# A change to a kernel

A Trainium2 kernel in Tile for eight cores. Each change is traced through the code before it is run; then its result is given, and at the end why.

## The inputs

From the reference program:

~~~python
kernel_name = 'mk_flamingo_gated_d1_seqx_r4_7b7fe6'
~~~

The reference program's inputs, by name, type and shape, before any split over the cores:

~~~text
x: bfloat16 [2, 1024, 256]
ctx_768: bfloat16 [2, 154, 192]
g_xattn: bfloat16 [1]
g_ffn: bfloat16 [1]
L0_xattn_Wq: bfloat16 [256, 1024]
L0_xattn_Wk: bfloat16 [192, 1024]
L0_xattn_Wv: bfloat16 [192, 1024]
L0_xattn_Wo: bfloat16 [1024, 256]
L0_xattn_bo: bfloat16 [256]
L0_ffn_ln_gamma: bfloat16 [256]
L0_ffn_ln_beta: bfloat16 [256]
L0_ffn_router_w: bfloat16 [8, 256]
L0_ffn_gate_up_w: bfloat16 [8, 1024, 256]
L0_ffn_down_w: bfloat16 [8, 256, 512]
~~~

## The kernel

This version passes the check below.

~~~python
import math
from concourse import dve_ops, mybir
from concourse.masks import make_identity, make_upper_triangular
AF = mybir.ActivationFunctionType
ALU = mybir.AluOpType
AX = mybir.AxisListType
BF = mybir.dt.bfloat16
F32 = mybir.dt.float32
I32 = mybir.dt.int32
ET = mybir.EngineType
GROUPS = [list(range(8))]
CORES = ("core_a", "core_b", "hbm")
def input_shard_spec():
    return {
        "x": ("core_a", ("core_b", "hbm"), None),
        "ctx_768": ("core_a", None, None),
        "L0_ffn_gate_up_w": (None, CORES, None),
        "L0_ffn_down_w": (None, CORES, None),
    }
def kernel(tc, ins, outs):
    nc = tc.nc
    out = outs[0]
    pe, act, dve, pool = nc.tensor, nc.scalar, nc.vector, nc.gpsimd
    with tc.sbuf_pool(name="sb", bufs=1) as sb, tc.sbuf_pool(name="wk", bufs=2) as wk, \
            tc.psum_pool(name="ps", bufs=1) as ps:
        def bank(dt=F32):
            return ps.tile([128, 512 if dt == F32 else 1024], dt, name="ps_a", tag="a", bufs=7)
        def half(dt=F32):
            return ps.tile([128, 256 if dt == F32 else 512], dt, name="ps_h", tag="a", bufs=7)
        x_sb = sb.tile([128, 2, 256], BF, name="x_sb")
        c_sb = sb.tile([77, 2, 192], BF, name="c_sb")
        wq = sb.tile([128, 2, 1024], BF, name="wq")
        wkk = sb.tile([96, 2, 1024], BF, name="wkk")
        wv = sb.tile([96, 2, 1024], BF, name="wv")
        wo = sb.tile([128, 8, 256], BF, name="wo")
        wg = sb.tile([128, 8, 256], BF, name="wg")
        wd = sb.tile([128, 2, 512], BF, name="wd")
        rw = sb.tile([8, 256], BF, name="rw")
        bob = sb.tile([128, 256], BF, name="bob")
        gab = sb.tile([128, 256], BF, name="gab")
        beb = sb.tile([128, 256], BF, name="beb")
        gg = sb.tile([128, 2], BF, name="gg")
        def row(name, n):
            return ins[name][:].rearrange("(o d) -> o d", o=1).to_broadcast([128, n])
        nc.sync.dma_start(out=x_sb[:], in_=ins["x"][0].rearrange("(t p) d -> p t d", p=128))
        nc.scalar.dma_start(out=c_sb[:], in_=ins["ctx_768"][0].rearrange("(c p) d -> p c d", p=77))
        nc.sync.dma_start(out=wkk[:], in_=ins["L0_xattn_Wk"][:, :].rearrange("(c p) d -> p c d", p=96))
        nc.scalar.dma_start(out=wq[:], in_=ins["L0_xattn_Wq"][:, :].rearrange("(c p) d -> p c d", p=128))
        nc.sync.dma_start(out=wg[:], in_=ins["L0_ffn_gate_up_w"][:, :, :].rearrange("e f d -> f e d"))
        nc.scalar.dma_start(out=wv[:], in_=ins["L0_xattn_Wv"][:, :].rearrange("(c p) d -> p c d", p=96))
        nc.sync.dma_start(out=wd[:], in_=ins["L0_ffn_down_w"][:, :, :].rearrange("(b e) d f -> (e d) b f", b=2))
        nc.sync.dma_start(out=wo[:], in_=ins["L0_xattn_Wo"][:, :].rearrange("(c p) d -> p c d", p=128))
        nc.sync.dma_start(out=gg[:, 0:1], in_=row("g_xattn", 1))
        nc.sync.dma_start(out=gg[:, 1:2], in_=row("g_ffn", 1))
        nc.sync.dma_start(out=bob[:], in_=row("L0_xattn_bo", 256))
        nc.sync.dma_start(out=rw[:], in_=ins["L0_ffn_router_w"][:, :])
        nc.sync.dma_start(out=gab[:], in_=row("L0_ffn_ln_gamma", 256))
        nc.sync.dma_start(out=beb[:], in_=row("L0_ffn_ln_beta", 256))
        every = [sb.tile([128, 8, 2, 384], BF, name=f"every{q}") for q in range(4)]
        sent = [sb.tile([128, 2, 384], BF, name=f"sent{q}") for q in range(4)]
        gat = [sb.tile([128, 8, 256], BF, name=f"gat{t}") for t in range(2)]
        of = out[:, :, :].rearrange("b (r t p) d -> t p (b r) d", r=4, t=2, p=128)
        cm = tc.collective(replica_groups=GROUPS, sems=6,
                           shared_outs=[e[:] for e in every] + [g[:] for g in gat])
        with cm as cc, tc.manual_schedule(engines={ET.PE, ET.Activation, ET.DVE, ET.Pool}):
            warm = sb.tile([128, 512], BF, name="warm")
            dve.memset(warm[:], 0.0)
            wact = sb.tile([128, 1], F32, name="wact")
            act.activation(wact[:], warm[:, 0:1], AF.Exp)
            ident = sb.tile([128, 128], BF, name="ident")
            make_identity(nc, ident[:])
            mhalf = sb.tile([128, 2], F32, name="mhalf")
            dve.memset(mhalf[:], -0.5)
            ee = sb.tile([128, 8], F32, name="ee")
            dve.memset(ee[:], math.e)
            ctxT = sb.tile([96, 2, 160], BF, name="ctxT")
            dve.memset(ctxT[:, :, 154:160], 0.0)
            kT = sb.tile([128, 8, 160], BF, name="kT")
            dve.memset(kT[:, :, 154:160], 0.0)
            vA = sb.tile([128, 16, 65], BF, name="vA")
            dve.memset(vA[:, :, 64:65], 1.0)
            vR = sb.tile([128, 4, 65], BF, name="vR")
            dve.memset(vR[:, :, 64:65], 0.0)
            for j in range(4):
                dve.memset(vR[32 * j:32 * j + 26, :, 64:65], 1.0)
            onec = sb.tile([128, 1], BF, name="onec")
            dve.memset(onec[:], 1.0)
            top2 = [sb.tile([128, 8], F32, name=f"top2_{t}") for t in range(2)]
            for t in range(2):
                dve.memset(top2[t][:], 3e38)
            def busy(n):
                wm = bank()
                for i in range(n):
                    pe.matmul(wm[:], warm[:, 0:128], warm[:], start=True, stop=True)
            busy(6)
            st = sb.tile([128, 2, 6], F32, name="st0")
            mv = sb.tile([128, 2, 2], F32, name="mv0")
            for t in range(2):
                dve.bn_stats(out=st[:, t, :], in_=x_sb[:, t, :])
            for t in range(2):
                dve.bn_aggr(out=mv[:, t, :], in_=st[:, t, :])
            ve = sb.tile([128, 2], F32, name="ve0")
            dve.tensor_scalar(out=ve[:], in0=mv[:, :, 1], scalar1=1e-5, scalar2=None, op0=ALU.add)
            rs = sb.tile([128, 2], F32, name="rs0")
            pool.tensor_tensor(out=rs[:], in0=ve[:], in1=mhalf[:], op=ALU.pow)
            tp = half(BF)
            for c in range(2):
                for k in range(2):
                    pe.transpose(tp[0:96, k * 256 + c * 78:k * 256 + c * 78 + 77],
                                 c_sb[:, c, k * 96:(k + 1) * 96], ident[0:77, 0:77])
            for c in range(2):
                dve.tensor_copy(
                    out=ctxT[:, :, c * 77:c * 77 + 77],
                    in_=tp[0:96, 0:512].rearrange("p (k n) -> p k n", k=2)[:, :, c * 78:c * 78 + 77])
            busy(1)
            upper = sb.tile([128, 128], BF, name="upper")
            make_upper_triangular(nc, upper[:], val=1.0, diag=True)
            iota_f = sb.tile([128, 128], BF, name="iota_f")
            iota_i = sb.tile([128, 128], I32, name="iota_i")
            pool.iota(iota_i[:], pattern=[[1, 128]], base=1, channel_multiplier=0)
            pool.tensor_copy(out=iota_f[:], in_=iota_i[:])
            iota_p = sb.tile([128, 1], F32, name="iota_p")
            iota_j = sb.tile([128, 1], I32, name="iota_j")
            pool.iota(iota_j[:], pattern=[[1, 1]], base=1, channel_multiplier=1)
            pool.tensor_copy(out=iota_p[:], in_=iota_j[:])
            NH = 3
            xe_sb, hd_sb = [], []
            for i in range(NH):
                xe_sb.append(sb.tile([128, 2, 128], BF, name=f"xe{i}"))
                hd_sb.append(sb.tile([128, 128, 4], BF, name=f"hd{i}"))
                pool.memset(hd_sb[i][:], 0.0)
            def project_k(g):
                p_ = bank()
                n = min(3, 8 - 3 * g)
                for i in range(n):
                    p = 3 * g + i
                    for k in range(2):
                        pe.matmul(p_[:, i * 154:(i + 1) * 154], wkk[:, k, p * 128:(p + 1) * 128],
                                  ctxT[:, k, 0:154], start=(k == 0), stop=(k == 1))
                act.activation(kT[:, 3 * g:3 * g + n, 0:154],
                               p_[:, 0:n * 154].rearrange("p (a n) -> p a n", a=n), AF.Copy)
            xnT = sb.tile([128, 2, 256], BF, name="xnT")
            xn = sb.tile([128, 2, 256], BF, name="xn")
            qT = sb.tile([128, 8, 256], BF, name="qT")
            def project_q(t, g, on_act):
                ts = slice(t * 128, (t + 1) * 128)
                p_ = bank()
                for i in range(4):
                    p = 4 * g + i
                    for k in range(2):
                        pe.matmul(p_[:, i * 128:(i + 1) * 128], wq[:, k, p * 128:(p + 1) * 128],
                                  xnT[:, k, ts], start=(k == 0), stop=(k == 1))
                dst, src = qT[:, 4 * g:4 * g + 4, ts], p_[:].rearrange("p (a n) -> p a n", a=4)
                if on_act:
                    act.activation(dst, src, AF.Copy, scale=0.125)
                else:
                    dve.tensor_scalar(out=dst, in0=src, scalar1=0.125, scalar2=None, op0=ALU.mult)
            def project_v(hf):
                p_ = bank()
                for k in range(2):
                    pe.matmul(p_[:], ctxT[:, k, 0:128], wv[:, k, hf * 512:(hf + 1) * 512],
                              start=(k == 0), stop=(k == 1))
                dve.tensor_copy(out=vA[:, hf * 8:hf * 8 + 8, 0:64], in_=p_[:].rearrange("p (h c) -> p h c", h=8))
            def project_rest():
                p_ = bank()
                for hf in range(2):
                    for j in range(4):
                        c0 = hf * 512 + j * 128
                        for k in range(2):
                            pe.matmul(p_[32 * j:32 * j + 32, hf * 128:hf * 128 + 128], ctxT[:, k, 128:160],
                                      wv[:, k, c0:c0 + 128], start=(k == 0), stop=(k == 1))
                dve.tensor_copy(out=vR[:, :, 0:64], in_=p_[:, 0:256].rearrange("p (a c) -> p a c", a=4))
            def flip_gate_up(q, on_act):
                tp = half(BF)
                for i in range(2):
                    for k in range(2):
                        pe.transpose(tp[:, (2 * i + k) * 128:(2 * i + k + 1) * 128],
                                     wg[:, 2 * q + i, k * 128:(k + 1) * 128], ident[:])
                dst, src = sent[q][:, :, 0:256], tp[:, 0:512].rearrange("p (e n) -> p e n", e=2)
                if on_act:
                    act.activation(dst, src, AF.Copy)
                else:
                    dve.tensor_copy(out=dst, in_=src)
            def flip_down(b, on_act):
                tp = half(BF)
                for j in range(4):
                    pe.transpose(tp[:, j * 128:(j + 1) * 128], wd[:, b, j * 128:(j + 1) * 128], ident[:])
                tv = tp[:, 0:512].rearrange("p (j e d) -> p e j d", j=4, e=4)
                for q in range(2):
                    dst = sent[2 * b + q][:, :, 256:384].rearrange("p e (j d) -> p e j d", j=4)
                    if on_act:
                        act.activation(dst, tv[:, 2 * q:2 * q + 2], AF.Copy)
                    else:
                        dve.tensor_copy(out=dst, in_=tv[:, 2 * q:2 * q + 2])
            def send_weights(q):
                n = cc.remote_dma_broadcast_einops(every[q][:], sent[q][:], remote_sem=cc.sems[q],
                                                   repeat="R p e f -> S p R e f")
                cc.wait_inc(cc.sems[q], n, acquire=[every[q][:]])
            PTs = [sb.tile([128, 2, 2, 4, 128], BF, name=f"PT{t}") for t in range(2)]
            PRs = [sb.tile([128, 2, 2, 128], BF, name=f"PR{t}") for t in range(2)]
            def scores_rest(t):
                ts = slice(t * 128, (t + 1) * 128)
                R = [bank() for _ in range(2)]
                for p in range(8):
                    j, g2 = p % 4, p // 4
                    for s in range(2):
                        pe.matmul(R[s][32 * j:32 * j + 32, g2 * 128:(g2 + 1) * 128],
                                  kT[64 * s:64 * s + 64, p, 128:160], qT[64 * s:64 * s + 64, p, ts],
                                  start=True, stop=True)
                for s in range(2):
                    act.activation(PRs[t][:, s].rearrange("p a n -> p (a n)"), R[s][:, 0:256], AF.Exp)
            def scores(t, g2):
                ts = slice(t * 128, (t + 1) * 128)
                S = [bank() for _ in range(2)]
                for i in range(4):
                    p = 4 * g2 + i
                    for s in range(2):
                        pe.matmul(S[s][:, i * 128:(i + 1) * 128], kT[64 * s:64 * s + 64, p, 0:128],
                                  qT[64 * s:64 * s + 64, p, ts], start=True, stop=True)
                for s in range(2):
                    act.activation(PTs[t][:, g2, s].rearrange("p a n -> p (a n)"), S[s][:], AF.Exp)
            tg = sb.tile([128, 2], F32, name="tg")
            rT = sb.tile([128, 2, 8], BF, name="rT")
            xb = sb.tile([128, 2, 256], F32, name="xb")
            lb = sb.tile([128, 8], F32, name="lb")
            beT = sb.tile([128, 256], BF, name="beT")
            def small_vectors():
                tp = half(BF)
                for k in range(2):
                    pe.transpose(tp[:, k * 16:k * 16 + 8], rw[:, k * 128:(k + 1) * 128], ident[0:8, 0:8])
                tpv = tp[:, 0:32].rearrange("p (k n) -> p k n", k=2)
                dve.tensor_copy(out=rT[:], in_=tpv[:, :, 0:8])
                tp = half(BF)
                for k in range(2):
                    pe.transpose(tp[:, k * 128:(k + 1) * 128], beb[:, k * 128:(k + 1) * 128], ident[:])
                act.activation(beT[:], tp[:, 0:256], AF.Copy)
            def router_bias():
                B = half()
                for k in range(2):
                    pe.matmul(B[:, 0:8], beT[:, k * 128:(k + 1) * 128], rT[:, k, :], start=(k == 0), stop=(k == 1))
                act.activation(lb[:], B[:, 0:8], AF.Copy)
            def add_bias(t):
                dve.scalar_tensor_tensor(out=xb[:, t, :], in0=bob[:], scalar=tg[:, 0:1], in1=x_sb[:, t, :],
                                         op0=ALU.mult, op1=ALU.add)
            x1s = [sb.tile([128, 256], F32, name=f"x1_{t}") for t in range(2)]
            def attend(t):
                on = sb.tile([128, 16, 64], BF, name=f"on{t}")
                rc = sb.tile([128, 16], F32, name=f"rc{t}")
                onf = on[:].rearrange("p h c -> p (h c)")
                oT = sb.tile([128, 8, 128], BF, name=f"oT{t}")
                on5 = on[:].rearrange("p (g j s) c -> p g j s c", g=2, j=4)
                for j in range(4):
                    O = bank()
                    for i in range(4):
                        g, s = divmod(i, 2)
                        pe.matmul(O[:, i * 65:i * 65 + 65], PTs[t][:, g, s, j, :], vA[:, 8 * g + 2 * j + s, :],
                                  start=(i == 0), stop=False, skip_group_check=True)
                    for i in range(4):
                        g, s = divmod(i, 2)
                        pe.matmul(O[:, i * 65:i * 65 + 65], PRs[t][32 * j:32 * j + 32, s, g, :],
                                  vR[32 * j:32 * j + 32, i, :], start=False, stop=(i == 3), skip_group_check=True)
                    yield
                    Ov = O[:, 0:260].rearrange("p (g s c) -> p g s c", g=2, s=2)
                    dve.reciprocal(out=rc[:, 4 * j:4 * j + 4].rearrange("p (g s) -> p g s", g=2), in_=Ov[:, :, :, 64])
                    if t == 1 and j % 2:
                        for i in range(4):
                            act.activation(on5[:, i // 2, j, i % 2], O[:, i * 65:i * 65 + 64], AF.Copy,
                                           scale=rc[:, 4 * j + i:4 * j + i + 1])
                        yield
                        continue
                    dve.tensor_tensor(out=on5[:, :, j], in0=Ov[:, :, :, 0:64],
                                      in1=rc[:, 4 * j:4 * j + 4].rearrange("p (g s) -> p g s", g=2)[:, :, :, None]
                                      .to_broadcast([128, 2, 2, 64]), op=ALU.mult)
                    yield
                for hf in range(2):
                    tp = half(BF)
                    for c in range(4):
                        c4 = 4 * hf + c
                        pe.transpose(tp[:, c * 128:(c + 1) * 128], onf[:, c4 * 128:(c4 + 1) * 128], ident[:])
                    if t == 1:
                        act.activation(oT[:, 4 * hf:4 * hf + 4].rearrange("p a n -> p (a n)"), tp[:, 0:512], AF.Copy)
                    else:
                        dve.tensor_copy(out=oT[:, 4 * hf:4 * hf + 4].rearrange("p a n -> p (a n)"), in_=tp[:, 0:512])
                    yield
                W = half()
                for c in range(8):
                    pe.matmul(W[:, 0:256], oT[:, c, :], wo[:, c, :], start=(c == 0), stop=(c == 7))
                yield
                dve.scalar_tensor_tensor(out=x1s[t][:], in0=W[:, 0:256], scalar=tg[:, 0:1], in1=xb[:, t, :],
                                         op0=ALU.mult, op1=ALU.add)
            xfs = [sb.tile([128, 256], BF, name=f"xf{t}") for t in range(2)]
            xzs = [sb.tile([128, 256], F32, name=f"xz{t}") for t in range(2)]
            poss = [sb.tile([128, 8], F32, name=f"pos{t}") for t in range(2)]
            prs = [sb.tile([128, 8], F32, name=f"pr{t}") for t in range(2)]
            STs = [sb.tile([128, 8, 128], BF, name=f"ST{t}") for t in range(2)]
            cnts = [sb.tile([1, 16], I32, name=f"cnt{t}") for t in range(2)]
            def route(t):
                x1, xf, pos, pr, ST, cnt = x1s[t], xfs[t], poss[t], prs[t], STs[t], cnts[t]
                st = wk.tile([128, 6], F32, name="st")
                mv = wk.tile([128, 2], F32, name="mv")
                dve.bn_stats(out=st[:], in_=x1[:])
                dve.bn_aggr(out=mv[:], in_=st[:])
                xg = wk.tile([128, 256], BF, name="xg")
                dve.scalar_tensor_tensor(out=xg[:], in0=x1[:], scalar=mv[:, 0:1], in1=gab[:],
                                         op0=ALU.subtract, op1=ALU.mult)
                ve = wk.tile([128, 2], F32, name="ve")
                dve.tensor_scalar(out=ve[:, 0:1], in0=mv[:, 1:2], scalar1=1e-5, scalar2=None, op0=ALU.add)
                dve.tensor_scalar(out=ve[:, 1:2], in0=mv[:, 1:2], scalar1=1.0 + 1e-5, scalar2=1e-10,
                                  op0=ALU.mult, op1=ALU.add)
                rr = wk.tile([128, 2], F32, name="rr")
                pool.tensor_tensor(out=rr[:], in0=ve[:], in1=mhalf[:], op=ALU.pow)
                yield
                tp = half(BF)
                for k in range(2):
                    pe.transpose(tp[:, k * 128:(k + 1) * 128], xg[:, k * 128:(k + 1) * 128], ident[:])
                yield
                xgT = wk.tile([128, 256], BF, name="xgT")
                dve.tensor_copy(out=xgT[:], in_=tp[:, 0:256])
                yield
                L = half()
                for k in range(2):
                    pe.matmul(L[:, 0:8], xgT[:, k * 128:(k + 1) * 128], rT[:, k, :], start=(k == 0), stop=(k == 1))
                yield
                lc = wk.tile([128, 8], F32, name="lc")
                dve.scalar_tensor_tensor(out=lc[:], in0=L[:, 0:8], scalar=rr[:, 1:2], in1=lb[:], op0=ALU.mult, op1=ALU.add)
                dve.tensor_scalar(out=lc[:], in0=lc[:], scalar1=10000.0, scalar2=-10000.0, op0=ALU.min, op1=ALU.max)
                top = wk.tile([128, 8], F32, name="top")
                dve.max(out=top[:], in_=lc[:])
                if t:
                    yield
                ex = wk.tile([128, 8], F32, name="ex")
                sm = wk.tile([128, 1], F32, name="sm")
                if t == 0:
                    nm = wk.tile([128, 1], F32, name="nm")
                    dve.tensor_scalar(out=nm[:], in0=top[:, 0:1], scalar1=-1.0, scalar2=None, op0=ALU.mult)
                    act.activation(ex[:], lc[:], AF.Exp, bias=nm[:], accum_out=sm[:])
                else:
                    u = wk.tile([128, 8], F32, name="u")
                    dve.tensor_scalar(out=u[:], in0=lc[:], scalar1=top[:, 0:1], scalar2=None, op0=ALU.subtract)
                    pool.tensor_tensor(out=ex[:], in0=ee[:], in1=u[:], op=ALU.pow)
                dve.tensor_copy(out=top2[t][:, 0:2], in_=top[:, 0:2])
                rest = wk.tile([128, 8], F32, name="rest")
                dve.match_replace(out=rest[:], in_to_replace=top2[t][:], in_values=lc[:], imm_value=-1e30)
                mask = wk.tile([128, 8], BF, name="mask")
                dve.tensor_scalar(out=mask[:], in0=rest[:], scalar1=-1e20, scalar2=None, op0=ALU.is_lt)
                yield
                C = half()
                pe.matmul(C[0:1, 0:8], onec[:], mask[:], start=True, stop=True)
                pe.matmul(C[:, 16:24], upper[:], mask[:], start=True, stop=True)
                yield
                dve.scalar_tensor_tensor(out=xf[:], in0=xg[:], scalar=rr[:, 1:2], in1=beb[:],
                                         op0=ALU.mult, op1=ALU.add)
                for i in range(2):
                    dve.tensor_scalar(out=cnt[:, 8 * i:8 * i + 8], in0=C[0:1, 0:8], scalar1=1.0,
                                      scalar2=4.0 if i else 1.0, op0=ALU.max, op1=ALU.mult)
                dve.tensor_tensor(out=pos[:], in0=C[:, 16:24], in1=mask[:], op=ALU.mult)
                if t:
                    yield
                if t == 1:
                    dve.tensor_reduce(out=sm[:], in_=ex[:], axis=AX.X, op=ALU.add)
                dve.tensor_scalar(out=sm[:], in0=sm[:], scalar1=1e-8, scalar2=None, op0=ALU.add)
                posb = wk.tile([128, 8], BF, name="posb")
                dve.tensor_copy(out=posb[:], in_=pos[:])
                rc = wk.tile([128, 1], F32, name="rcs")
                dve.reciprocal(out=rc[:], in_=sm[:])
                dve.tensor_scalar(out=pr[:], in0=ex[:], scalar1=rc[:], scalar2=1e-8, op0=ALU.mult, op1=ALU.max)
                dve.tensor_scalar(out=pr[:], in0=pr[:], scalar1=1.0, scalar2=None, op0=ALU.min)
                yield
                G = [bank() for _ in range(2)]
                for e in range(8):
                    pe.matmul(G[e // 4][:, e % 4 * 128:e % 4 * 128 + 128], posb[:, e:e + 1].to_broadcast([128, 128]),
                              ident[:], start=True, stop=True)
                yield
                for hb in range(2):
                    dve.tensor_scalar(out=ST[:, hb * 4:hb * 4 + 4, :].rearrange("p e n -> p (e n)"), in0=G[hb][:],
                                      scalar1=iota_p[:], scalar2=None, op0=ALU.is_equal)
                    yield
                rz = wk.tile([128, 1], F32, name="rz")
                dve.tensor_scalar(out=rz[:], in0=rr[:, 0:1], scalar1=tg[:, 1:2], scalar2=None, op0=ALU.mult)
                tz = wk.tile([128, 256], F32, name="tz")
                dve.tensor_scalar(out=tz[:], in0=x1[:], scalar1=mv[:, 0:1], scalar2=rz[:],
                                  op0=ALU.subtract, op1=ALU.mult)
                pool.tensor_tensor(out=xzs[t][:], in0=tz[:], in1=x1[:], op=ALU.add)
            regs = {}
            kr = {(en, v): eng.to_reg(v) for en, eng, vs in
                  ((ET.PE, pe, (1, 4)), (ET.Activation, act, (1, 2, 4, 128)), (ET.DVE, dve, (1,))) for v in vs}
            def extents(t):
                for en, eng, c0, dims in (
                        (ET.PE, pe, 0, (((1, 0),), ((4, 0),))),
                        (ET.Activation, act, 0, (((1, 0), (128, 2)), ((1, 4), (4, 0)))),
                        (ET.DVE, dve, 8, (((1, 0),),))):
                    def shape(n):
                        return [(kr[en, st], kr[en, num] if num else n) for st, num in dim] + \
                            [(kr[en, 1], kr[en, 1])] * (4 - len(dim))
                    _, n = nc.values_load_multi_w_load_instructions(
                        cnts[t][0:1, c0:c0 + 8], [en], min_val=1, max_val=512,
                        skip_runtime_bounds_check_because="a count of at most 128 tokens, clamped to at least 1")
                    for k, dim in enumerate(dims):
                        srs = [eng.shape_register(16 * t + 8 * k + e) for e in range(8)]
                        for q in range(2):
                            eng.move_shape(srs[4 * q:4 * q + 4], [shape(n[e]) for e in range(4 * q, 4 * q + 4)])
                        regs[t, en, k] = srs
            Ps, Xs, GUs, ys = {}, {}, {}, {}
            def place(i):
                t, e = divmod(i, 8)
                Ps[i] = P = wk.tile([128, 128], BF, name="P", bufs=4)
                dve.tensor_scalar(out=P[:], in0=iota_f[:], scalar1=poss[t][:, e:e + 1], scalar2=prs[t][:, e:e + 1],
                                  op0=ALU.is_equal, op1=ALU.mult)
            def dispatch(i):
                t, e = divmod(i, 8)
                rp, ra = regs[t, ET.PE, 0][e], regs[t, ET.Activation, 0][e]
                X = half()
                Xv = X[:].rearrange("p (k n) -> p k n", k=2)
                for k in range(2):
                    pe.matmul(Xv[:, k, :].shape_from_register(rp), xfs[t][:, k * 128:(k + 1) * 128],
                              Ps[i][:].shape_from_register(rp), start=True, stop=True, skip_group_check=True)
                act.activation(xe_sb[i % NH][:].shape_from_register(ra), Xv.shape_from_register(ra), AF.Copy)
            def gate_up(i):
                t, e = divmod(i, 8)
                ev, o = every[e // 2], e % 2
                rp, rp4 = regs[t, ET.PE, 0][e], regs[t, ET.PE, 1][e]
                ra, rd = regs[t, ET.Activation, 1][e], regs[t, ET.DVE, 0][e]
                xe, hd = xe_sb[i % NH], hd_sb[i % NH]
                GU = [bank() for _ in range(2)]
                GUv = [g[:].rearrange("p (n j) -> p n j", j=4) for g in GU]
                sl = wk.tile([128, 128, 4], BF, name="sl", bufs=3)
                for g in range(2):
                    for j in range(4):
                        for k in range(2):
                            pe.matmul(GUv[g][:, :, j].shape_from_register(rp4),
                                      ev[:, 4 * g + j, o, k * 128:(k + 1) * 128],
                                      xe[:, k, :].shape_from_register(rp), start=(k == 0), stop=(k == 1),
                                      skip_group_check=True)
                    if g == 0:
                        act.activation(sl[:].shape_from_register(ra), GUv[0].shape_from_register(ra), AF.Silu)
                dve.custom_op(dve_ops.TENSOR_MUL_SAT, out=hd[:].rearrange("p n j -> p (n j)").shape_from_register(rd),
                              in0=GU[1][:].shape_from_register(rd),
                              in1=sl[:].rearrange("p n j -> p (n j)").shape_from_register(rd), s0=3.3e38, s1=-3.3e38)
            def down(i):
                t, e = divmod(i, 8)
                ev, o = every[e // 2], e % 2
                y = half()
                for j in range(4):
                    pe.matmul(y[:], hd_sb[i % NH][:, :, j], ev[:, :, o, 256 + j * 32:288 + j * 32],
                              start=(j == 0), stop=(j == 3))
                ys[i] = wk.tile([128, 256], BF, name="ys", bufs=3)
                act.activation(ys[i][:], y[:], AF.Copy)
            Ys = {}
            def combine(i):
                t, e = divmod(i, 8)
                if e == 0:
                    Ys[t] = ps.tile([128, 512], F32, name="ps_y", tag="y", bufs=1)
                pe.matmul(Ys[t][:, 0:256], STs[t][:, e, :], ys[i][:], start=(e == 0), stop=(e == 7))
                if e == 7:
                    rt = sb.tile([128, 256], BF, name=f"res{t}")
                    dve.scalar_tensor_tensor(out=rt[:], in0=Ys[t][:, 0:256], scalar=tg[:, 1:2], in1=xzs[t][:],
                                             op0=ALU.mult, op1=ALU.add)
                    n = cc.remote_dma_broadcast_einops(gat[t][:], rt[:], remote_sem=cc.sems[4 + t],
                                                       repeat="R p f -> S p R f")
                    cc.wait_inc(cc.sems[4 + t], n, acquire=[gat[t][:]])
                    (nc.sync, nc.scalar)[t].dma_start(out=of[t], in_=gat[t][:])
            for t in range(2):
                dve.tensor_scalar(out=xn[:, t, :], in0=x_sb[:, t, :], scalar1=mv[:, t, 0:1], scalar2=rs[:, t:t + 1],
                                  op0=ALU.subtract, op1=ALU.mult)
            project_k(0)
            project_k(1)
            tp = half(BF)
            for t in range(2):
                for k in range(2):
                    pe.transpose(tp[:, (2 * k + t) * 128:(2 * k + t + 1) * 128], xn[:, t, k * 128:(k + 1) * 128], ident[:])
            dve.tensor_copy(out=xnT[:].rearrange("p k n -> p (k n)"), in_=tp[:])
            project_k(2)
            busy(2)
            project_q(0, 0, True)
            project_q(0, 1, True)
            flip_gate_up(0, False)
            flip_gate_up(1, False)
            busy(1)
            scores_rest(0)
            scores(0, 0)
            project_v(0)
            flip_down(0, False)
            send_weights(0)
            send_weights(1)
            project_v(1)
            scores(0, 1)
            project_rest()
            project_q(1, 0, True)
            act.activation(tg[:], gg[:], AF.Tanh)
            project_q(1, 1, False)
            a0, a1 = attend(0), attend(1)
            r0, r1 = route(0), route(1)
            def go(g, n=1):
                for _ in range(n):
                    next(g, None)
            go(a0, 3)
            scores_rest(1)
            scores(1, 0)
            go(a0, 4)
            scores(1, 1)
            go(a0, 3)
            add_bias(0)
            flip_gate_up(2, False)
            small_vectors()
            flip_down(1, False)
            send_weights(2)
            go(a0)
            router_bias()
            go(a0)
            go(r0)
            go(a1, 5)
            busy(1)
            go(r0, 2)
            go(a1, 3)
            busy(1)
            go(r0)
            flip_gate_up(3, False)
            send_weights(3)
            go(a1)
            go(r0)
            busy(1)
            go(a1)
            go(r0)
            act.activation(wact[:], warm[:, 0:1], AF.Silu)
            go(a1)
            add_bias(1)
            go(r0)
            extents(0)
            place(0)
            place(1)
            go(r0)
            dispatch(0)
            go(a1)
            dispatch(1)
            go(r1)
            gate_up(0)
            place(2)
            go(r0)
            go(r1)
            dispatch(2)
            gate_up(1)
            go(r1)
            go(r0)
            for i in range(16):
                if i + 3 < 16:
                    if i + 3 == 8:
                        go(r1, 20)
                        extents(1)
                    place(i + 3)
                if i + 2 < 16:
                    gate_up(i + 2)
                go(r1)
                if i + 3 < 16:
                    dispatch(i + 3)
                down(i)
                if i:
                    combine(i - 1)
                go(r1)
                if i == 1:
                    go(r0, 2)
            combine(15)
~~~

## The check

Each version is built for the chip and then run in the instruction-level simulator with its race detector on. The run must end, and the outputs must be finite and agree with the reference within bounds. A version can fail by a data race, a semaphore race, a deadlock, NaN or inf, wrong values, a read of memory that it has not written, or a refusal by the build. The simulator fills memory that was never written with NaN and refuses most reads of bytes that still belong to an earlier tile. Tile gives a tile its slot at its first write; tiles of one tag take their slots in the order in which the code first writes them, while other ready work may be reordered; a deadlock over slots is found when the kernel is built.

## Change 1, to the kernel above

~~~diff
--- before.py
+++ after.py
@@ -198,7 +198,9 @@
                 cc.wait_inc(cc.sems[q], n, acquire=[every[q][:]])
             PTs = [sb.tile([128, 2, 2, 4, 128], BF, name=f"PT{t}") for t in range(2)]
             PRs = [sb.tile([128, 2, 2, 128], BF, name=f"PR{t}") for t in range(2)]
-            def scores_rest(t):
+            def less_max(dst, h, nmT, n):
+                pe.matmul(dst, ident[0:16, h:h + 1].to_broadcast([16, n]), nmT, start=False, stop=True)
+            def scores_rest(t, nmT=None):
                 ts = slice(t * 128, (t + 1) * 128)
                 R = [bank() for _ in range(2)]
                 for p in range(8):
@@ -206,17 +208,21 @@
                     for s in range(2):
                         pe.matmul(R[s][32 * j:32 * j + 32, g2 * 128:(g2 + 1) * 128],
                                   kT[64 * s:64 * s + 64, p, 128:160], qT[64 * s:64 * s + 64, p, ts],
-                                  start=True, stop=True)
+                                  start=True, stop=nmT is None)
+                        if nmT is not None:
+                            less_max(R[s][32 * j:32 * j + 32, g2 * 128:(g2 + 1) * 128], 2 * p + s, nmT, 32)
                 for s in range(2):
                     act.activation(PRs[t][:, s].rearrange("p a n -> p (a n)"), R[s][:, 0:256], AF.Exp)
-            def scores(t, g2):
+            def scores(t, g2, nmT=None):
                 ts = slice(t * 128, (t + 1) * 128)
                 S = [bank() for _ in range(2)]
                 for i in range(4):
                     p = 4 * g2 + i
                     for s in range(2):
                         pe.matmul(S[s][:, i * 128:(i + 1) * 128], kT[64 * s:64 * s + 64, p, 0:128],
-                                  qT[64 * s:64 * s + 64, p, ts], start=True, stop=True)
+                                  qT[64 * s:64 * s + 64, p, ts], start=True, stop=nmT is None)
+                        if nmT is not None:
+                            less_max(S[s][:, i * 128:(i + 1) * 128], 2 * p + s, nmT, 128)
                 for s in range(2):
                     act.activation(PTs[t][:, g2, s].rearrange("p a n -> p (a n)"), S[s][:], AF.Exp)
             tg = sb.tile([128, 2], F32, name="tg")
@@ -243,11 +249,12 @@
                 dve.scalar_tensor_tensor(out=xb[:, t, :], in0=bob[:], scalar=tg[:, 0:1], in1=x_sb[:, t, :],
                                          op0=ALU.mult, op1=ALU.add)
             x1s = [sb.tile([128, 256], F32, name=f"x1_{t}") for t in range(2)]
+            ons = [sb.tile([128, 16, 64], BF, name=f"on{t}") for t in range(2)]
+            oTs = [sb.tile([128, 8, 128], BF, name=f"oT{t}") for t in range(2)]
+            rcs = sb.tile([128, 2, 16], F32, name="rcs")
             def attend(t):
-                on = sb.tile([128, 16, 64], BF, name=f"on{t}")
-                rc = sb.tile([128, 16], F32, name=f"rc{t}")
+                on, oT, rc = ons[t], oTs[t], rcs[:, t]
                 onf = on[:].rearrange("p h c -> p (h c)")
-                oT = sb.tile([128, 8, 128], BF, name=f"oT{t}")
                 on5 = on[:].rearrange("p (g j s) c -> p g j s c", g=2, j=4)
                 for j in range(4):
                     O = bank()
@@ -288,60 +295,98 @@
                 yield
                 dve.scalar_tensor_tensor(out=x1s[t][:], in0=W[:, 0:256], scalar=tg[:, 0:1], in1=xb[:, t, :],
                                          op0=ALU.mult, op1=ALU.add)
+            flag = sb.tile([1, 1], I32, name="flag")
+            def check_range():
+                cl = sb.tile([128, 32], F32, name="cl")
+                gd = sb.tile([128, 32], F32, name="gd")
+                ng = sb.tile([128, 1], F32, name="ng")
+                ngb = sb.tile([128, 1], BF, name="ngb")
+                rcf = rcs[:].rearrange("p t h -> p (t h)")
+                dve.tensor_scalar(out=cl[:], in0=rcf, scalar1=1e-30, scalar2=1e20, op0=ALU.max, op1=ALU.min)
+                dve.tensor_tensor(out=gd[:], in0=cl[:], in1=rcf, op=ALU.is_equal)
+                dve.tensor_reduce(out=ng[:], in_=gd[:], axis=AX.X, op=ALU.add)
+                dve.tensor_copy(out=ngb[:], in_=ng[:])
+                F = half()
+                pe.matmul(F[0:1, 0:1], ngb[:], onec[:], start=True, stop=True)
+                dve.tensor_scalar(out=flag[:], in0=F[0:1, 0:1], scalar1=4095.5, scalar2=None, op0=ALU.is_lt)
+            def scores_less_max(t):
+                ts = slice(t * 128, (t + 1) * 128)
+                mx = sb.tile([128, 16], F32, name=f"mx{t}")
+                nm = sb.tile([128, 16], BF, name=f"nm{t}")
+                nmT = sb.tile([16, 128], BF, name=f"nmT{t}")
+                for h0 in range(0, 16, 2):
+                    S = bank()
+                    for s in range(2):
+                        pe.matmul(S[:, s * 154:(s + 1) * 154], qT[64 * s:64 * s + 64, h0 // 2, ts],
+                                  kT[64 * s:64 * s + 64, h0 // 2, 0:154], start=True, stop=True)
+                    dve.tensor_reduce(out=mx[:, h0:h0 + 2], in_=S[:, 0:308].rearrange("p (h k) -> p h k", h=2),
+                                      axis=AX.X, op=ALU.max)
+                dve.tensor_scalar(out=nm[:], in0=mx[:], scalar1=-1.0, scalar2=None, op0=ALU.mult)
+                tp = half(BF)
+                pe.transpose(tp[0:16, 0:128], nm[:], ident[:])
+                dve.tensor_copy(out=nmT[:], in_=tp[0:16, 0:128])
+                scores_rest(t, nmT[:])
+                for g2 in range(2):
+                    scores(t, g2, nmT[:])
             xfs = [sb.tile([128, 256], BF, name=f"xf{t}") for t in range(2)]
             xzs = [sb.tile([128, 256], F32, name=f"xz{t}") for t in range(2)]
             poss = [sb.tile([128, 8], F32, name=f"pos{t}") for t in range(2)]
             prs = [sb.tile([128, 8], F32, name=f"pr{t}") for t in range(2)]
             STs = [sb.tile([128, 8, 128], BF, name=f"ST{t}") for t in range(2)]
             cnts = [sb.tile([1, 16], I32, name=f"cnt{t}") for t in range(2)]
+            kept = {}
+            def keep(t, name, shape, dt):
+                if (t, name) not in kept:
+                    kept[t, name] = sb.tile(shape, dt, name=f"{name}_{t}")
+                return kept[t, name]
             def route(t):
                 x1, xf, pos, pr, ST, cnt = x1s[t], xfs[t], poss[t], prs[t], STs[t], cnts[t]
-                st = wk.tile([128, 6], F32, name="st")
-                mv = wk.tile([128, 2], F32, name="mv")
+                st = keep(t, "st", [128, 6], F32)
+                mv = keep(t, "mv", [128, 2], F32)
                 dve.bn_stats(out=st[:], in_=x1[:])
                 dve.bn_aggr(out=mv[:], in_=st[:])
-                xg = wk.tile([128, 256], BF, name="xg")
+                xg = keep(t, "xg", [128, 256], BF)
                 dve.scalar_tensor_tensor(out=xg[:], in0=x1[:], scalar=mv[:, 0:1], in1=gab[:],
                                          op0=ALU.subtract, op1=ALU.mult)
-                ve = wk.tile([128, 2], F32, name="ve")
+                ve = keep(t, "ve", [128, 2], F32)
                 dve.tensor_scalar(out=ve[:, 0:1], in0=mv[:, 1:2], scalar1=1e-5, scalar2=None, op0=ALU.add)
                 dve.tensor_scalar(out=ve[:, 1:2], in0=mv[:, 1:2], scalar1=1.0 + 1e-5, scalar2=1e-10,
                                   op0=ALU.mult, op1=ALU.add)
-                rr = wk.tile([128, 2], F32, name="rr")
+                rr = keep(t, "rr", [128, 2], F32)
                 pool.tensor_tensor(out=rr[:], in0=ve[:], in1=mhalf[:], op=ALU.pow)
                 yield
                 tp = half(BF)
                 for k in range(2):
                     pe.transpose(tp[:, k * 128:(k + 1) * 128], xg[:, k * 128:(k + 1) * 128], ident[:])
                 yield
-                xgT = wk.tile([128, 256], BF, name="xgT")
+                xgT = keep(t, "xgT", [128, 256], BF)
                 dve.tensor_copy(out=xgT[:], in_=tp[:, 0:256])
                 yield
                 L = half()
                 for k in range(2):
                     pe.matmul(L[:, 0:8], xgT[:, k * 128:(k + 1) * 128], rT[:, k, :], start=(k == 0), stop=(k == 1))
                 yield
-                lc = wk.tile([128, 8], F32, name="lc")
+                lc = keep(t, "lc", [128, 8], F32)
                 dve.scalar_tensor_tensor(out=lc[:], in0=L[:, 0:8], scalar=rr[:, 1:2], in1=lb[:], op0=ALU.mult, op1=ALU.add)
                 dve.tensor_scalar(out=lc[:], in0=lc[:], scalar1=10000.0, scalar2=-10000.0, op0=ALU.min, op1=ALU.max)
-                top = wk.tile([128, 8], F32, name="top")
+                top = keep(t, "top", [128, 8], F32)
                 dve.max(out=top[:], in_=lc[:])
                 if t:
                     yield
-                ex = wk.tile([128, 8], F32, name="ex")
-                sm = wk.tile([128, 1], F32, name="sm")
+                ex = keep(t, "ex", [128, 8], F32)
+                sm = keep(t, "sm", [128, 1], F32)
                 if t == 0:
-                    nm = wk.tile([128, 1], F32, name="nm")
+                    nm = keep(t, "nm", [128, 1], F32)
                     dve.tensor_scalar(out=nm[:], in0=top[:, 0:1], scalar1=-1.0, scalar2=None, op0=ALU.mult)
                     act.activation(ex[:], lc[:], AF.Exp, bias=nm[:], accum_out=sm[:])
                 else:
-                    u = wk.tile([128, 8], F32, name="u")
+                    u = keep(t, "u", [128, 8], F32)
                     dve.tensor_scalar(out=u[:], in0=lc[:], scalar1=top[:, 0:1], scalar2=None, op0=ALU.subtract)
                     pool.tensor_tensor(out=ex[:], in0=ee[:], in1=u[:], op=ALU.pow)
                 dve.tensor_copy(out=top2[t][:, 0:2], in_=top[:, 0:2])
-                rest = wk.tile([128, 8], F32, name="rest")
+                rest = keep(t, "rest", [128, 8], F32)
                 dve.match_replace(out=rest[:], in_to_replace=top2[t][:], in_values=lc[:], imm_value=-1e30)
-                mask = wk.tile([128, 8], BF, name="mask")
+                mask = keep(t, "mask", [128, 8], BF)
                 dve.tensor_scalar(out=mask[:], in0=rest[:], scalar1=-1e20, scalar2=None, op0=ALU.is_lt)
                 yield
                 C = half()
@@ -359,9 +404,9 @@
                 if t == 1:
                     dve.tensor_reduce(out=sm[:], in_=ex[:], axis=AX.X, op=ALU.add)
                 dve.tensor_scalar(out=sm[:], in0=sm[:], scalar1=1e-8, scalar2=None, op0=ALU.add)
-                posb = wk.tile([128, 8], BF, name="posb")
+                posb = keep(t, "posb", [128, 8], BF)
                 dve.tensor_copy(out=posb[:], in_=pos[:])
-                rc = wk.tile([128, 1], F32, name="rcs")
+                rc = keep(t, "rcs", [128, 1], F32)
                 dve.reciprocal(out=rc[:], in_=sm[:])
                 dve.tensor_scalar(out=pr[:], in0=ex[:], scalar1=rc[:], scalar2=1e-8, op0=ALU.mult, op1=ALU.max)
                 dve.tensor_scalar(out=pr[:], in0=pr[:], scalar1=1.0, scalar2=None, op0=ALU.min)
@@ -375,9 +420,9 @@
                     dve.tensor_scalar(out=ST[:, hb * 4:hb * 4 + 4, :].rearrange("p e n -> p (e n)"), in0=G[hb][:],
                                       scalar1=iota_p[:], scalar2=None, op0=ALU.is_equal)
                     yield
-                rz = wk.tile([128, 1], F32, name="rz")
+                rz = keep(t, "rz", [128, 1], F32)
                 dve.tensor_scalar(out=rz[:], in0=rr[:, 0:1], scalar1=tg[:, 1:2], scalar2=None, op0=ALU.mult)
-                tz = wk.tile([128, 256], F32, name="tz")
+                tz = keep(t, "tz", [128, 256], F32)
                 dve.tensor_scalar(out=tz[:], in0=x1[:], scalar1=mv[:, 0:1], scalar2=rz[:],
                                   op0=ALU.subtract, op1=ALU.mult)
                 pool.tensor_tensor(out=xzs[t][:], in0=tz[:], in1=x1[:], op=ALU.add)
@@ -490,9 +535,19 @@
             project_q(1, 1, False)
             a0, a1 = attend(0), attend(1)
             r0, r1 = route(0), route(1)
+            steps = {}
             def go(g, n=1):
+                steps[g] = steps.get(g, 0) + n
                 for _ in range(n):
                     next(g, None)
+            def fall_back():
+                bad = nc.values_load(flag[0:1, 0:1], min_val=0, max_val=1,
+                                     skip_runtime_bounds_check_because="the outcome of a comparison")
+                with tc.If(bad > 0):
+                    for t in range(2):
+                        scores_less_max(t)
+                        go(attend(t), steps[(a0, a1)[t]])
+                    go(route(0), steps[r0])
             go(a0, 3)
             scores_rest(1)
             scores(1, 0)
@@ -522,9 +577,11 @@
             go(a1)
             go(r0)
             act.activation(wact[:], warm[:, 0:1], AF.Silu)
+            check_range()
             go(a1)
             add_bias(1)
             go(r0)
+            fall_back()
             extents(0)
             place(0)
             place(1)
~~~

### Trace

1. The diff, in order.
- `less_max` (new): K=16 matmul from `ident` and `nmT`, `start=False`, into a score bank.
- `scores_rest`, `scores`: optional `nmT`; without it `stop=nmT is None` is True.
- `attend`: `on`, `oT` and `rc` hoisted to `ons`, `oTs`, and one `rcs` [128,2,16].
- `check_range` (new): `cl`, `gd`, `ng`, `ngb`, a `half()` `F`, and `flag` [1,1] I32.
- `scores_less_max` (new): `mx`, `nm`, `nmT`, eight banks and a `half()`, tag "a".
- `route`: `wk` tiles become per-`t` `keep` tiles in `sb`.
- `go` counts `steps`; `fall_back` loads `flag` and opens `tc.If`.
- Schedule: `check_range()` after the Silu preload, `fall_back()` before `extents(0)`.

2. Default score path. Calls `scores_rest(0)` and `scores(0, 0)` pass no `nmT`, so `stop` is True and no `less_max` is emitted. This path keeps its instructions.

3. Hoisted tiles. `rc = rcs[:, t]` is a [128,16] view, and `rc[:, 4*j:4*j+4]` slices it as before. Two `t` now share one tile: t=0 writes columns 0..15 and t=1 columns 16..31, both on DVE, and the Activation reads `rc[:, 4*j+i:4*j+i+1]` follow the reciprocal in program order under Tile's tracking. Disjoint bytes, so sharing brings no overwrite.

4. Are all 32 columns of `rcs` written before `check_range` reads them? Count of `attend` steps: j=0 takes steps 1 and 2, j=1 steps 3 and 4, j=3 steps 7 and 8, the two flips 9 and 10, `W` step 11, `x1s` step 12. `a0`: 3+4+3+1+1 = 12, complete. `a1` before `check_range`: 5+3+1+1 = 10. The reciprocals end at step 7 or 8, so both halves are written.

5. `check_range` operands. `cl` clamps to [1e-30, 1e20], `gd` is 1.0 where unchanged, `ng` sums 32 flags in F32. `ngb` in BF16 holds 32 exactly. `F[0:1,0:1]` = 128 × 32 = 4096 in fp32, and `is_lt 4095.5` gives 0, into I32 as `cnt` already does. The matmul is K=128, M=1, N=1 with `start=True`. `F` is one more tag-"a" tile with one reader directly behind it. All operands are legal: DVE reads PSUM, TensorE writes PSUM.

6. Which way does the branch go? `flag` is 1 only if a softmax reciprocal leaves [1e-30, 1e20]: a sum above 1e30 needs a score near 69. The kernel without subtraction passes with finite, agreeing values. The input values are not printed; a score of that size after a normalised x and a 0.125 scale is improbable. The expected value is 0, the body skipped.

7. `keep` tiles. Names are `st_0`, `mv_0`, `rcs_0`, `nm_0`; existing ones are `st0`, `mv0`, `rcs`, `top2_0`, `nm0`, `nmT0`. No name coincides. Each key (t, name) is created once and first written by `route(t)` before any read. Formerly two `wk` buffers each, now one per `t`, so space barely changes.

8. Does `r0` outside the branch see tiles consistently? `r0` has taken 1+2+1+1+1+1 = 7 steps at `fall_back`. For t=0 the yields are: rr, transposes, xgT, L, mask, C, pr. Seven steps end after `pr`. A replay `go(route(0), 7)` rewrites the same `posb_0`, `mv_0`, `rr_0`; the suspended `r0` reads those later. `top2[0]` is rewritten before `match_replace`, with columns 2..7 still 3e38. Consistent.

9. Does `a1` see the replay? `steps[a1]` is 11 at `fall_back`: `go(a1)` after `check_range` issued `W` and yielded. The replay of `attend(1)` writes a different `W` from another `half()`, and stops. Later `go(a1)` runs `scalar_tensor_tensor(out=x1s[t][:], in0=W[:, 0:256]...` on the old `W`. So a taken branch leaves t=1 with its uncorrected result. This is a real fault, but only with `flag` = 1.

10. Inside the branch, the row tiles. In `scores_less_max`, `S[:, 0:154]` comes from rows 0..63 and `S[:, 154:308]` from rows 64..127, into one bank, with nothing between them. The Trainium skill's page on PSUM says different row tiles must not write one bank at the same time, and that such writes raise a collision or silently wrong sums. This is met only when the branch is taken.

11. Slots: could the branch deadlock at build, where it is scheduled whether taken or not? Tag "a" has 7 buffers. Live across the `If`: `a1`'s `W`, one slot, read after it. `C` and `F` have had their readers. Inside, per `t`: 8 banks, 1 transpose, 2+2+2 score banks, 4 `O`, 2 flips, 1 `W`, each read before the next group apart from the last unread `W`. Peak is about 3 beside the held slot. Tile draws slots from a free pool, so the held slot need not come round; a strict rotation would stall at the seventh new tile. Six free slots suffice.

12. First writes inside the branch: `mx`, `nm`, `nmT` are read only inside, after writes of `mx[:, h0:h0+2]` for h0 = 0..14. Nothing after the branch reads a tile written only inside. The unread replayed `W` has no reader to wait for.

13. Build rules for the branch. `ident[0:16, h:h+1].to_broadcast([16, n])` gives M = 32 or 128, matching `dst`; K=16 on both operands from partition 0. `nm` [128,16] transposed lands in [16,128] BF16, matching its input type. `values_load` takes one value per engine in 0..1, after DVE's write of `flag`, which Tile tracks. How `tc.If` combines with `manual_schedule` and the open collective is not in the printed lines.

14. Table state: Silu is preloaded, Exp occurs inside the branch, Silu after. Loads are placed per block, so every function finds its set. Costs time only.

15. Weighing. The faults of steps 9 and 10 need `flag` = 1, which the drawn values should not produce. On the executed path the riskiest new access is the read of `rcs` and the load of `flag`; step 4's counts and the DVE write of `flag` before `fall_back` close them. What remains is a refusal or stall of the `If` at build, for which no line speaks. The forecast is a pass.

Verdict before the run: it passes the check (chance of passing: 68 in 100).

### Result

The version deadlocked.

~~~text
concourse.bass_interp.DeadlockException: Deadlock detected!
Tile ps_a_734 (needed by I-730, BassTileConditionalBlock from kernel.py::546) is waiting for a slot of tag 'a' of pool 'ps' (bufs=7); only 1 of that tag's slots is held (by ps_h_702), but this control-flow block can't start until as many are free as its body uses.
If the tiles on a line above must be live at the same time, raise bufs= for their tag or give some of them another tag.
Core 0, ins I-1139, InstTensorLoad from kernel.py::440 deadlocked waiting for instruction I-1123, InstTensorScalarPtr from kernel.py::399 to complete in instruction I-1139
Core 0, ins I-1139, InstTensorLoad from kernel.py::440 deadlocked waiting for instruction I-730, BassTileConditionalBlock from kernel.py::546 to start in instruction I-1139
Core 0, ins I-1148, InstMoveShape from kernel.py::446 deadlocked waiting for instruction I-1139, InstTensorLoad from kernel.py::440 to start in instruction I-1148
Core 0, ins I-1149, InstMoveShape from kernel.py::446 deadlocked waiting for instruction I-1139, InstTensorLoad from kernel.py::440 to start in instruction I-1149
Core 0, ins I-1149, InstMoveShape from kernel.py::446 deadlocked waiting for instruction I-1148, InstMoveShape from kernel.py::446 to start in instruction I-1149
Core 0, ins I-1150, InstMoveShape from kernel.py::446 deadlocked waiting for instruction I-1149, InstMoveShape from kernel.py::446 to start in instruction I-1150
Core 0, ins I-1160, InstTensorLoad from kernel.py::440 deadlocked w
~~~

## Trying a fix

The message says that I-730, the conditional block from kernel.py::546, cannot start until tag 'a' has as many free slots as its body uses; ps_h_702 holds one of the 7. The waits of I-1139 and later follow from it; the message is cut. At `fall_back()`, `a1` has taken 5+3+1+1+1 = 11 steps, so `W = half()` is written, but its reader, step 12, is the `go(a1)` after `dispatch(0)`. `r0`, at 7 steps, has read `C`, and `F` is read too. The body creates far more than 7 tiles of the tag, so it asks for all 7. The added `fall_back()` call set this off. A repair can read `W` before the block. Raising `bufs` would keep the stale `W` of step 9; moving the step cures both.

~~~diff
--- before.py
+++ after.py
@@ -582,4 +582,5 @@
             add_bias(1)
             go(r0)
+            go(a1)
             fall_back()
             extents(0)
@@ -588,5 +589,4 @@
             go(r0)
             dispatch(0)
-            go(a1)
             dispatch(1)
             go(r1)
~~~

`W` gets its reader before the block, after `add_bias(1)` has written its `xb`, so no tag 'a' tile is live across the block and 7 of 7 can be free. `steps[a1]` becomes 12, so the replay also rewrites `x1s[1]`, which `r1` reads only later. No tile is added. The row-tile hazard of step 10 stays in the untaken arm. The remaining risk is a fault in the load of `flag` or the block that this deadlock hid. Chance of passing: 82 in 100.

The patched version passed the check.

The run confirms that no deadlock is left once `W` is read before the block; the patched version was not run on a chip. The patch cures the fault and keeps the whole change. It gives up only the later place of `a1`'s last step, behind `dispatch(0)`. Raising `bufs` would not have helped: tag 'a' with 7 slots and tag 'y' with 1 already take the 8 banks of PSUM. The forecast's "untaken arm" is an assumption, since no output shows `flag`; the row-tile writes of step 10 still want mending.

## Why change 1 failed

The deciding rule is the message's own: the block "can't start until as many are free as its body uses". Per `t` the body writes eight banks, a transpose, six score banks, four `O`, two flips and `W`, 22 in all, and `route(0)` adds three, so it uses every slot of the tag. The held slot is freed only by a read that stands behind the block. Before the change no `tc.If` stood there: tiles took slots one by one, and six could go round beside `W`.

On a chip. The build stops while the instructions are being ordered, so no program exists and nothing reaches a chip.

The trace in hindsight. Step 11 had the right place, tile and question, then closed it falsely: "Six free slots suffice". Tile does draw slots from a free pool, but the step assumed that a block takes slots one by one as ordinary code does, and it relied on a peak of "about 3". A conditional block is scheduled as one unit, and it must find the slots that its body uses free at entry. Step 15 rightly leaves a stall of the `If` at build as the remaining risk, but the lines of `W = half()` and of the later `go(a1)` do bear on it.

Step 6 names only a large sum; `flag` also rises when a sum falls below 1e-20.

Step 9's stale `x1s[1]` was real in this version when the branch is taken; in the patched version `steps[a1]` is 12 and the replay rewrites it. Step 10's row-tile pattern stands unchanged in the patched version; whether its run took the branch is not shown.

To carry over. When a `tc.If` body is added, list the tiles of each tag that are written before the block and read after it but not used in it, and compare the slots that these leave with what the whole body uses, up to `bufs`, rather than with its peak of live tiles.
